# A change to a kernel

A Trainium2 kernel in Tile. Each change is traced through the code before it is run; then its result is given, and at the end why.

## The inputs

From the reference program:

~~~python
kernel_name = 'mk_conv_seq_d4_conv_nhwc64_106bd7'
~~~

The reference program's inputs, by name, type and shape:

~~~text
x: float32 [4, 64, 64, 64]
L0_conv_Wq: float32 [64, 64]
L0_conv_bq: float32 [64]
L0_conv_Wk: float32 [64, 64]
L0_conv_bk: float32 [64]
L0_conv_Wv: float32 [64, 64]
L0_conv_bv: float32 [64]
L0_conv_gamma: float32 [1]
L1_conv_ln1_g: float32 [64]
L1_conv_ln1_b: float32 [64]
L1_conv_pw1_w: float32 [64, 256]
L1_conv_pw1_b: float32 [256]
L1_conv_dw_w: float32 [3, 3, 1, 256]
L1_conv_dw_b: float32 [256]
L1_conv_sca_w: float32 [128, 128]
L1_conv_sca_b: float32 [128]
L1_conv_pw2_w: float32 [128, 64]
L1_conv_pw2_b: float32 [64]
L1_conv_beta: float32 [1, 1, 1, 64]
L1_conv_ln2_g: float32 [64]
L1_conv_ln2_b: float32 [64]
L1_conv_pw3_w: float32 [64, 256]
L1_conv_pw3_b: float32 [256]
L1_conv_pw4_w: float32 [128, 64]
L1_conv_pw4_b: float32 [64]
L1_conv_gamma: float32 [1, 1, 1, 64]
L3_conv_g_W: float32 [64, 32]
L3_conv_g_b: float32 [32]
L3_conv_phi_W: float32 [64, 32]
L3_conv_phi_b: float32 [32]
L3_conv_theta_W: float32 [64, 32]
L3_conv_theta_b: float32 [32]
L3_conv_w_W: float32 [32, 64]
L3_conv_w_b: float32 [64]
L3_conv_gamma: float32 [64]
L3_conv_beta: float32 [64]
~~~

## The kernel

This version passes the check below. Parts that the changes do not touch are left out, as marked.

~~~python
from contextlib import ExitStack
import concourse.bass as bass
import concourse.tile as tile
from concourse import mybir
from concourse.masks import make_identity
from concourse._compat import with_exitstack
F32 = mybir.dt.float32
AF = mybir.ActivationFunctionType
ALU = mybir.AluOpType
AX = mybir.AxisListType
PSUM = bass.MemoryType.PSUM
@with_exitstack
def general_path(ctx: ExitStack, tc: tile.TileContext, a: dict, out: bass.AP):
    nc = tc.nc
    B, H, W, C = a["x"].shape
    N = H * W
    assert (B, H, W, C) == (4, 64, 64, 64)
    EPS1, EPS3 = 1e-6, 1e-3
    const = ctx.enter_context(tc.tile_pool(name="const", bufs=1))
    keep = ctx.enter_context(tc.tile_pool(name="keep", bufs=1))
    big = ctx.enter_context(tc.tile_pool(name="big", bufs=3))
    xp = ctx.enter_context(tc.tile_pool(name="xp", bufs=3))
    wk = ctx.enter_context(tc.tile_pool(name="wk", bufs=8))
    vp = ctx.enter_context(tc.tile_pool(name="vp", bufs=1))
    sm = ctx.enter_context(tc.tile_pool(name="sm", bufs=3))
    pp = ctx.enter_context(tc.tile_pool(name="pp", bufs=2, space=PSUM))
    pa = ctx.enter_context(tc.tile_pool(name="pa", bufs=2, space=PSUM))
    def new_ps():
        return pp.tile([128, 1024], F32, tag="ps", name="ps")
    def new_acc():
        return pa.tile([128, 1024], F32, tag="acc", name="acc")
    def new_wk():
        return wk.tile([128, 1024], F32, tag="wk", name="wk")
    def new_big():
        return big.tile([128, 66 * 66], F32, tag="big", name="big")
    def new_x():
        return xp.tile([128, 32 * 65], F32, tag="x", name="x")[:, 0:2048]
    def new_xp():
        t = xp.tile([128, 32 * 65], F32, tag="x", name="x")
        return t.rearrange("p (w h) -> p w h", h=65)
    mm = nc.tensor.matmul
    act = nc.scalar.activation
    stt = nc.vector.scalar_tensor_tensor
    xr = keep.tile([128, 2, N], F32, name="xr")
    wy = keep.tile([128, 2, W, C], F32, name="wy")
    for bp in range(2):
        src = a["x"][2 * bp : 2 * bp + 2].rearrange("b h w c -> (b h) (w c)")
# ... lines 48 to 50 left out
    ident = const.tile([128, 128], F32, name="ident")
    make_identity(nc, ident)
    jmat = const.tile([128, 128], F32, name="jmat")
# ... lines 54 to 56 left out
    cmat = const.tile([128, 128], F32, name="cmat")
    nc.vector.tensor_sub(cmat, ident, jmat)
    bnmat = const.tile([128, 128], F32, name="bnmat")
    nc.gpsimd.memset(bnmat, 1.0 / (B * N))
    ones = const.tile([128, 64], F32, name="ones")
    nc.gpsimd.memset(ones, 1.0)
    eps1 = const.tile([128, 1], F32, name="eps1")
    nc.gpsimd.memset(eps1, EPS1)
    eps3 = const.tile([128, 1], F32, name="eps3")
# ... lines 66 to 83 left out
    rows = const.tile([n_rows, 128], F32, name="rows")
# ... lines 85 to 97 left out
    vec = const.tile([128, n_rows], F32, name="vec")
    ps = new_ps()
# ... lines 100 to 104 left out
    def V(nm, i=0, lo=0, hi=128):
        k = col[nm] + i
        return vec[lo:hi, k : k + 1]
    gam0 = const.tile([128, 1], F32, name="gam0")
# ... lines 109 to 111 left out
    def bcast_rows(nm):
        n = a[nm].shape[0]
        t = const.tile([128, n], F32, name="bc_" + nm)
        nc.gpsimd.dma_start(
            out=t, in_=a[nm].rearrange("(o n) -> o n", o=1).to_broadcast([128, n])
        )
        return t
# ... lines 119 to 123 left out
    def load2(nm):
        n = a[nm].shape[1]
        t = const.tile([128, n], F32, name="w_" + nm)
        for d in range(2):
            nc.gpsimd.dma_start(out=t[64 * d : 64 * d + 64, :], in_=a[nm])
        return t
# ... lines 130 to 133 left out
    def doubled(nm):
        n = a[nm].shape[1]
        t = const.tile([128, 2, 64], F32, name="d_" + nm)
        if n < 64:
            nc.gpsimd.memset(t, 0.0)
        for d in range(2):
            for e in range(2):
                nc.gpsimd.dma_start(out=t[64 * d : 64 * d + 64, e, 0:n], in_=a[nm])
        return t.rearrange("p e n -> p (e n)")
# ... lines 143 to 146 left out
    sca = const.tile([128, 128], F32, name="sca")
    nc.gpsimd.dma_start(out=sca, in_=a["L1_conv_sca_w"])
    pw2 = const.tile([128, C], F32, name="pw2")
    nc.gpsimd.dma_start(out=pw2, in_=a["L1_conv_pw2_w"])
    pw4 = const.tile([128, C], F32, name="pw4")
    nc.gpsimd.dma_start(out=pw4, in_=a["L1_conv_pw4_w"])
    www = const.tile([128, 65], F32, name="www")
# ... lines 154 to 157 left out
    diag = const.tile([128, 9, 128], F32, name="diag")
    for k in range(9):
        nc.vector.tensor_scalar_mul(diag[:, k, :], ident, V("L1_conv_dw_w", 2 * k))
    pwb = const.tile([128, 2, 2], F32, name="pwb")
# ... lines 162 to 164 left out
        ps = new_ps()
# ... lines 166 to 168 left out
    resb = const.tile([128, 2], F32, name="resb")
# ... lines 170 to 184 left out
    def tok(x, s, j):
        if len(x.shape) == 3:
            return x[64 * s : 64 * s + 64, bass.ts(j, 8), 0:64]
        return x[64 * s : 64 * s + 64, bass.ts(j, 512)]
    def layer0(x):
# ... lines 190 to 198 left out
        v = vp.tile([128, 32, C], F32, tag="v", name="v")
# ... lines 200 to 215 left out
        before = None
        for t in range(33):
            now = None
            if t < 32:
                e = [new_wk() for _ in range(4)]
                nmx = sm.tile([128, 4], F32, tag="nmx", name="nmx")
                sums = sm.tile([128, 4], F32, tag="sums", name="sums")
                vq = sm.tile([128, 4, C], F32, tag="vq", name="vq")
# ... lines 224 to 248 left out
            if now:
                nm = sm.tile([128, 1], F32, tag="nm", name="nm")
                nc.vector.tensor_reduce(nm, nmx, AX.X, ALU.min)
                wr = sm.tile([128, 4], F32, tag="wr", name="wr")
                act(wr, nmx, AF.Exp, bias=nm, scale=-1.0)
                tot = sm.tile([128, 1], F32, tag="tot", name="tot")
                prod = sm.tile([128, 4], F32, tag="prod", name="prod")
                stt(prod, sums, 1.0, wr, ALU.mult, ALU.mult, accum_out=tot)
                rec = sm.tile([128, 1], F32, tag="rec", name="rec")
# ... lines 258 to 288 left out
    def layer1(x):
# ... lines 290 to 316 left out
        ysum = sm.tile([128, 4], F32, tag="ysum", name="ysum")
# ... lines 318 to 347 left out
        ytot = sm.tile([128, 1], F32, tag="ytot", name="ytot")
        nc.vector.tensor_reduce(ytot, ysum, AX.X, ALU.add)
        ps = new_ps()
        mm(ps[:, 0:1], sca, ytot, start=True, stop=True)
        ch = sm.tile([128, 1], F32, tag="ch", name="ch")
        nc.vector.tensor_scalar(ch, ps[:, 0:1], 1.0 / N, V("L1_conv_sca_b"), ALU.mult, ALU.add)
        pw2s = sm.tile([128, C], F32, tag="pw2s", name="pw2s")
# ... lines 355 to 397 left out
    def neg_max(nmr, lhs, rhs, chunks):
        mx = sm.tile([128, 8, 4], F32, tag="mx", name="mx")
# ... lines 400 to 405 left out
        nm = sm.tile([128, 8], F32, tag="nm8", name="nm8")
        nc.vector.tensor_reduce(nm, mx, AX.X, ALU.max, negate=True)
        ps = new_ps()
        nc.tensor.transpose(ps[0:8, 0:128], nm, ident)
        nc.vector.tensor_copy(nmr, ps[0:8, 0:128])
    def layer2(x, b):
# ... lines 412 to 421 left out
        def maxima(ib):
            nmr = sm.tile([8, 128], F32, tag="nmr", name="nmr")
            neg_max(
                nmr,
                lambda r, ic: ko[0:64, bass.ts(ic, 128)],
                lambda r, jc: ko[0:64, bass.ts(jc, 512)],
                range(8 * ib, 8 * ib + 8),
            )
            nc.sync.dma_start(
                out=qm[64:65, bass.ts(ib, 1024)].rearrange("o (t n) -> o t n", t=8), in_=nmr
            )
# ... lines 433 to 480 left out
    def layer3(b):
# ... lines 482 to 502 left out
        gx = vp.tile([128, 32, 33], F32, tag="gx", name="gx")
# ... lines 504 to 519 left out
        def maxima(nb):
            nmr = sm.tile([8, 128], F32, tag="nmr", name="nmr")
# ... lines 522 to 534 left out
        for nb in range(4):
# ... lines 536 to 570 left out
            for r in range(2):
# ... lines 572 to 576 left out
                rec = sm.tile([128, 8], F32, tag="rec8", name="rec8")[p0 : p0 + 64, :]
# ... lines 578 to 592 left out
    def channel_mean(src):
        ps = new_ps()
        for bp in range(2):
            part = sm.tile([128, C], F32, tag="part", name="part")
            nc.vector.tensor_reduce(part, src(bp).rearrange("p w c -> p c w"), AX.X, ALU.add)
            mm(ps[:, 0:C], bnmat, part, start=bp == 0, stop=bp == 1)
        return ps[:, 0:C]
    mean = const.tile([128, C], F32, name="mean")
    nc.vector.tensor_copy(mean, channel_mean(lambda bp: wy[:, bp]))
    def squares(bp):
        nc.vector.tensor_sub(wy[:, bp], wy[:, bp], mean.unsqueeze(1).to_broadcast([128, W, C]))
        t = new_big()[:, 0:N].rearrange("p (w c) -> p w c", c=C)
        act(t, wy[:, bp], AF.Square)
        return t
    scale = const.tile([128, C], F32, name="scale")
    act(scale, channel_mean(squares), AF.Sqrt, bias=eps3)
# ... lines 609 to 621 left out
LO, HI = 1e-26, 1e26
@with_exitstack
def fast_path(ctx: ExitStack, tc: tile.TileContext, a: dict, out: bass.AP, bad):
    nc = tc.nc
    B, H, W, C = a["x"].shape
    N = H * W
    assert (B, H, W, C) == (4, 64, 64, 64)
    EPS1, EPS3 = 1e-6, 1e-3
    const = ctx.enter_context(tc.tile_pool(name="const", bufs=1))
    keep = ctx.enter_context(tc.tile_pool(name="keep", bufs=1))
    big = ctx.enter_context(tc.tile_pool(name="big", bufs=5))
    ep = ctx.enter_context(tc.tile_pool(name="ep", bufs=6))
    tp = ctx.enter_context(tc.tile_pool(name="tp", bufs=2))
    xn = ctx.enter_context(tc.tile_pool(name="xn", bufs=1))
    sm = ctx.enter_context(tc.tile_pool(name="sm", bufs=2))
    pp = ctx.enter_context(tc.tile_pool(name="pp", bufs=3, space=PSUM))
    pa = ctx.enter_context(tc.tile_pool(name="pa", bufs=2, space=PSUM))
    PW = 65
    def new_ps(name="ps"):
        return pp.tile([128, 1024], F32, tag="ps", name=name)
    def new_acc(name="acc"):
        return pa.tile([128, 512], F32, tag="acc", name=name)
    def new_e(name="e"):
        return ep.tile([128, 2048], F32, tag="e", name=name)
    def new_t(name="t"):
        return tp.tile([128, 1024], F32, tag="t", name=name)
    def new_big(name):
        return big.tile([128, 4096], F32, tag="big", name=name)
    def new_pad(name="pad"):
        return big.tile([128, 66 * PW + 2], F32, tag="pad", name=name, bufs=1)
    mm = nc.tensor.matmul
    act = nc.scalar.activation
    stt = nc.vector.scalar_tensor_tensor
    X = keep.tile([128, B, 2048], F32, name="X")
    by_rows = "h (p q w) c -> p h q (w c)"
    rows_x = []
    def fetch_x(b, queues):
        if b % 2 == 0:
            fetch_x.both = new_big("xr")
        t = fetch_x.both[:, bass.ts(b % 2, 2048)].rearrange("p (q n) -> p q n", n=128)
        src = a["x"][b].rearrange(by_rows, p=2, q=16)
        for g in range(2):
            for p in range(2):
                (queues[p] if b == 0 else queues[g]).dma_start(
                    out=t[64 * p : 64 * p + 64, bass.ts(g, 8)], in_=src[p, :, bass.ts(g, 8)]
                )
        rows_x.append(t)
    qk = const.tile([64, 128], F32, name="qk")
# ... lines 670 to 672 left out
    bq = const.tile([64, 1], F32, name="bq")
    nc.sync.dma_start(out=bq, in_=a["L0_conv_bq"].rearrange("(n o) -> n o", o=1))
    gam0 = const.tile([128, 1], F32, name="gam0")
# ... lines 676 to 678 left out
    ident = const.tile([128, 128], F32, name="ident")
    make_identity(nc, ident)
    def blocks(nm, weight, n_out, places, width):
        t = const.tile([128, width], F32, name=nm)
        nc.gpsimd.memset(t, 0.0)
        for s, o in places:
            nc.gpsimd.dma_start(out=t[64 * s : 64 * s + 64, o : o + n_out], in_=a[weight])
        return t
    wv = blocks("wv", "L0_conv_Wv", 64, [(0, 0), (1, 64)], 128)
    def bcast_rows(nm):
        n = a[nm].shape[0]
        t = const.tile([128, n], F32, name="bc_" + nm)
        nc.gpsimd.dma_start(
            out=t, in_=a[nm].rearrange("(o n) -> o n", o=1).to_broadcast([128, n])
        )
        return t
# ... lines 695 to 723 left out
    vec = const.tile([128, n_rows], F32, name="vec")
    for b in range(1, B):
        fetch_x(b, (nc.sync, nc.sync))
    def V(nm, i=0, lo=0, hi=128):
        k = col[nm] + i
        return vec[lo:hi, k : k + 1]
    gb = bcast_rows("L3_conv_g_b")
    pw1 = blocks("pw1", "L1_conv_pw1_w", 256, [(0, 0), (1, 0)], 256)
    sca = const.tile([128, 128], F32, name="sca")
    nc.gpsimd.dma_start(out=sca, in_=a["L1_conv_sca_w"])
    pw2 = const.tile([128, C], F32, name="pw2")
    nc.gpsimd.dma_start(out=pw2, in_=a["L1_conv_pw2_w"])
    pw3 = blocks("pw3", "L1_conv_pw3_w", 256, [(0, 0), (1, 0)], 256)
    pw4 = const.tile([128, C], F32, name="pw4")
# ... lines 738 to 741 left out
    wo = const.tile([128, C], F32, name="wo")
    for k in range(4):
        nc.gpsimd.dma_start(out=wo[32 * k : 32 * k + 32, :], in_=a["L3_conv_w_W"])
    wq = const.tile([128, 128], F32, name="wq")
    bqk = const.tile([128, 1], F32, name="bqk")
    cmat = const.tile([128, 128], F32, name="cmat")
    nc.gpsimd.memset(cmat, 0.0)
    jsel = const.tile([128, 32], F32, name="jsel")
# ... lines 750 to 753 left out
    eps1 = const.tile([128, 1], F32, name="eps1")
    nc.gpsimd.memset(eps1, EPS1)
    eps3 = const.tile([128, 1], F32, name="eps3")
    nc.gpsimd.memset(eps3, EPS3)
    ones = const.tile([128, 64], F32, name="ones")
    nc.gpsimd.memset(ones, 1.0)
    half = const.tile([128, 256], F32, name="half")
    pwb = const.tile([128, 2, 2], F32, name="pwb")
    resb = const.tile([128, 2], F32, name="resb")
    def fold_qk():
        ps = new_ps()
# ... lines 765 to 771 left out
        ps = new_ps()
# ... lines 773 to 781 left out
        ps = new_ps()
# ... lines 783 to 785 left out
        ps = new_ps()
# ... lines 787 to 797 left out
        ps = new_ps()
# ... lines 799 to 811 left out
    sums0 = const.tile([128, B, 32], F32, name="sums0")
    sums2 = const.tile([128, B, 32], F32, name="sums2")
    inv3 = const.tile([128, 2 * B + 1], F32, name="inv3")
    bst = const.tile([128, B, 2, 2, 6], F32, name="bst")
    def load_x(b):
        for g in range(2):
            ps = new_ps()
            for i in range(8):
                nc.tensor.transpose(ps[:, bass.ts(i, 128)], rows_x[b][:, 8 * g + i, :], ident)
            (nc.vector.tensor_copy if g else nc.scalar.copy)(X[:, b, bass.ts(g, 1024)], ps)
            yield 3.0
    def tok(x, s, j):
        return x[64 * s : 64 * s + 64, bass.ts(j, 512)]
    items, due = [], {}
    def at(i, fn):
        due.setdefault(i, []).append(fn)
    class Lane:
        def __init__(self):
            self.now, self.next, self.gens = 0.0, 0.0, []
        def add(self, *gens):
            if not self.gens:
                self.next = self.now
            self.gens += gens
        def step(self):
            try:
                self.next = max(self.next, self.now - 8.0) + next(self.gens[0])
            except StopIteration:
                self.gens.pop(0)
        def tick(self, us):
            self.now += us
            while self.gens and self.next <= self.now:
                self.step()
        def drain(self):
            while self.gens:
                self.step()
# ... lines 847 to 850 left out
    def project0(b):
# ... lines 852 to 856 left out
        for j, w in once if b else ((0, "q"), (0, "v"), (1, "q"), (2, "q"), (1, "v"), (3, "q")):
            ps = new_ps()
            if w == "once":
                for o in range(2):
                    for s in range(2):
# ... lines 862 to 864 left out
                        )
                qs = m.q.rearrange("p (s n) -> p s n", s=2)
                for o in range(2):
                    own, other = slice(64 * o, 64 * o + 64), slice(64 - 64 * o, 128 - 64 * o)
                    n = bass.ts(2 * j + o, 512)
                    nc.vector.tensor_scalar_add(
                        qs[own, :, n], ps[own, :].rearrange("p (s n) -> p s n", s=2), bqk[own, :]
                    )
                    nc.sync.dma_start(out=qs[other, :, n], in_=qs[own, :, n])
            elif w == "q":
                for o in range(0, 128, 64):
                    for s in range(2):
# ... lines 877 to 880 left out
                for s in range(2):
                    nc.vector.tensor_scalar_add(
                        m.q[:, 2048 * s + 512 * j : 2048 * s + 512 * j + 512], ps[:, bass.ts(s, 512)], bqk
                    )
            else:
                for i in range(8):
                    mm(ps[:, bass.ts(i, 128)], x[:, bass.ts(8 * j + i, 128)], wv, start=True, stop=True)
                for s in range(2):
# ... lines 889 to 892 left out
                    )
            yield 3.4
    def layer0(b):
        x, m, first = X[:, b], im[b], len(items)
        tiles = {}
        def scores(t):
            es = [new_e() for _ in range(2)]
            zs = sm.tile([128, 4], F32, tag="zs", name="zs", bufs=4)
            vq = sm.tile([128, C], F32, tag="vq", name="vq", bufs=4)
            for g in range(4):
                ps = new_ps()
                for c in range(2):
                    for r in range(2):
                        rows_ = slice(64 * r, 64 * r + 64)
                        mm(
                            ps[64 * c : 64 * c + 64, bass.ts(r, 512)],
# ... lines 909 to 911 left out
                act(
                    es[g // 2][:, bass.ts(g % 2, 1024)], ps, AF.Exp, bias=SHIFT0,
                    accum_out=zs[:, g : g + 1],
                )
            tiles[t] = es, vq, zs
        def scale(t):
            es, vq, zs = tiles[t]
            tot = sums0[:, b, t : t + 1]
            nc.vector.tensor_reduce(tot, zs, AX.X, ALU.add)
            rec = sm.tile([128, 1], F32, tag="rec", name="rec")
            nc.vector.reciprocal(rec, tot)
            nc.vector.tensor_scalar_mul(vq, m.v[:, t, :], rec)
        def products(p, half):
            accs = [new_acc() for _ in range(2)]
            for t in (2 * p, 2 * p + 1):
                es, vq, _ = tiles[t]
                for g in range(2):
                    for r in range(2):
                        mm(
                            accs[g][64 * r : 64 * r + 64, :], vq,
                            es[half][:, 1024 * g + 512 * r : 1024 * g + 512 * r + 512],
                            start=t == 2 * p, stop=t == 2 * p + 1,
                        )
            for g in range(2):
                cols = bass.ts(2 * half + g, 512)
                stt(
                    (x if p == 15 else m.y)[:, cols], accs[g], gam0,
                    (m.y if p else x)[:, cols], ALU.mult, ALU.add,
                )
        for t in range(32):
            items.append((lambda t=t: scores(t), 3.6))
        for p in range(16):
            for half in range(2):
                at(first + 2 * p + 2 + half, lambda p=p, half=half: products(p, half))
        for t in range(32):
            at(first + t, lambda t=t: scale(t))
    def norm(x, y):
        sq = [new_t("sq"), new_t("sq")]
        for i in range(2):
            act(sq[i], x[:, bass.ts(i, 1024)], AF.Square)
        yield 4.0
        ps = new_ps()
        for i, src in enumerate(((x, x), (sq[0], sq[1]))):
            for j in range(4):
                c = 512 * j if i == 0 else 512 * (j % 2)
                mm(
                    ps[32 * j : 32 * j + 32, bass.ts(i, 512)], jsel, src[j // 2][:, c : c + 512],
                    start=True, stop=True,
                )
        t = new_t()
        act(t[:, 0:512], ps[:, 0:512], AF.Square)
        stt(t[:, 0:512], t[:, 0:512], -1.0, ps[:, 512:1024], ALU.mult, ALU.add)
        yield 5.0
        act(t[:, 0:512], t[:, 0:512], AF.Ln, bias=eps1)
        act(t[:, 512:1024], t[:, 0:512], AF.Exp, scale=-0.5)
        yield 4.0
        for j in range(4):
            for h in range(2):
# ... lines 970 to 973 left out
                )
        yield 14.0
        for jp in range(2):
            cols = bass.ts(jp, 1024)
            nc.vector.tensor_mul(y[:, cols], y[:, cols], x[:, cols])
            yield 1.8
    def layer1(b):
        x = X[:, b]
        def pointwise(ps, w, r, src, j):
            for o in range(0, 128, 64):
                for s in range(2):
                    mm(
                        ps[o : o + 64, bass.ts(s, 512)],
                        w[64 * s : 64 * s + 64, 128 * r + o : 128 * r + o + 64],
                        tok(src, s, j), start=True, stop=True,
                    )
        y = xn.tile([128, 2048], F32, tag="xn", name="xn")
        yield from norm(x, y)
        yg = new_big("yg")
        yw = yg.rearrange("c (s q p h) -> c p q s h", s=2, p=2, h=H)
        ysum = sm.tile([128, 8], F32, tag="ysum", name="ysum")
# ... lines 995 to 1038 left out
        ytot = sm.tile([128, 1], F32, tag="ytot", name="ytot")
        nc.vector.tensor_reduce(ytot, ysum, AX.X, ALU.add)
        yield 5.0
        ps = new_ps()
        mm(ps[:, 0:1], sca, ytot, start=True, stop=True)
        ch = sm.tile([128, 1], F32, tag="ch", name="ch")
        nc.vector.tensor_scalar(ch, ps[:, 0:1], 1.0 / N, V("L1_conv_sca_b"), ALU.mult, ALU.add)
        pw2s = sm.tile([128, C], F32, tag="pw2s", name="pw2s", bufs=1)
# ... lines 1047 to 1060 left out
        z = xn.tile([128, 2048], F32, tag="xn", name="xn")
# ... lines 1062 to 1092 left out
    def layer2(b):
        x, m, first = X[:, b], im[b], len(items)
        xw = x.rearrange("p (w h) -> p w h", h=H)
        m.ph = None
        m.zs = sm.tile([128, 32, 4], F32, tag="zs2", name="zs2")
        es, acc = {}, {}
        quads = ((0, 0), (1, 0), (0, 1), (1, 1))
        def scores(n):
            ib = n // 8
            for jb in range(4 * (n % 8), 4 * (n % 8) + 4):
                ps = new_ps()
                for r, c in quads:
                    rows_ = slice(64 * r, 64 * r + 64)
                    mm(
                        ps[64 * c : 64 * c + 64, bass.ts(r, 512)],
# ... lines 1108 to 1112 left out
                es[n, jb] = e[:, bass.ts(jb % 2, 1024)]
                act(es[n, jb], ps, AF.Exp, bias=SHIFT2, accum_out=m.zs[:, jb, ib : ib + 1])
        def products(n):
            ib = n // 8
            if n % 8 == 0:
                acc[0], acc[1] = new_acc(), new_acc()
            for jb in range(4 * (n % 8), 4 * (n % 8) + 4):
                for r, c in quads:
                    rows_ = slice(64 * r, 64 * r + 64)
                    mm(
                        acc[r][64 * c : 64 * c + 64, :], xw[rows_, jb, :],
                        es[n, jb][rows_, bass.ts(c, 512)], start=jb == 0, stop=jb == 31,
                    )
            if n % 8 == 7:
                if m.ph is None:
                    m.ph = new_big("ph")
                nc.scalar.copy(m.ph[:, 2048:2560], acc[0])
                nc.vector.tensor_add(m.ph[:, 2048:2560], m.ph[:, 2048:2560], acc[1])
        def turn(ib):
            ps = new_ps()
            for i in range(4):
                nc.tensor.transpose(
                    ps[:, bass.ts(i, 128)], m.ph[:, 2048 + 128 * i : 2176 + 128 * i], ident
                )
            nc.vector.tensor_copy(
                m.ph[:, bass.ts(ib, 512)].rearrange("p (r q h) -> p q r h", r=2, q=4),
                ps[:, 0:512].rearrange("p (q r h) -> p q r h", q=4, r=2),
            )
        for n in range(32):
            items.append((lambda n=n: scores(n), 4.6))
            at(first + n + 1, lambda n=n: products(n))
            if n % 8 == 7:
                at(first + n + 2, lambda n=n: turn(n // 8))
    def close2(b):
        x, m = X[:, b], im[b]
        nc.vector.tensor_reduce(sums2[:, b, :], m.zs, AX.X, ALU.add)
        rz = sm.tile([128, 32], F32, tag="rz2", name="rz2")
        nc.vector.reciprocal(rz, sums2[:, b, :])
        for i in range(4):
            d = m.ph[:, bass.ts(i, 512)].rearrange("p (w h) -> p w h", h=H)
            nc.vector.tensor_mul(d, d, rz[:, bass.ts(i, 8)].unsqueeze(2).to_broadcast([128, 8, H]))
            xs = x[:, bass.ts(i, 512)]
            nc.vector.tensor_add(xs, xs, m.ph[:, bass.ts(i, 512)])
            yield 2.0 if i < 3 else 6.0
    wys, early = {}, []
    def open3(b):
        x, m = X[:, b], im[b]
        m.tg = new_big("tg")
        m.th = m.tg[:, 0:1024]
        m.gx = m.tg[:, 1024:2048].rearrange("p (t d) -> p t d", d=32)
        ps = new_ps()
        for nb in range(2):
            for jj in range(2):
                for s in range(2):
                    k = 2 * s + jj
                    mm(
                        ps[32 * k : 32 * k + 32, bass.ts(nb, 512)], thw[64 * s : 64 * s + 64, :],
                        tok(x, s, 2 * nb + jj), start=True, stop=True,
                    )
        nc.vector.tensor_scalar_add(m.th, ps, V("L3_conv_theta_b"))
        yield 3.5
        ps, own = new_ps(), m.tg[:, 2048:3072].rearrange("p (s n) -> p s n", s=2)
        for j in range(4):
            for s in range(2):
                mm(
                    ps[32 * j : 32 * j + 32, bass.ts(s, 512)], phw[64 * s : 64 * s + 64, :],
                    tok(x, s, j), start=True, stop=True,
                )
        nc.vector.tensor_scalar_add(own, ps.rearrange("p (s n) -> p s n", s=2), V("L3_conv_phi_b"))
        keys = m.ph[:, 0:N].rearrange("p (s n) -> p s n", s=2)
        for j in range(4):
            for k in range(4):
                nc.sync.dma_start(
                    out=keys[32 * k : 32 * k + 32, :, bass.ts(j, 512)],
                    in_=own[32 * j : 32 * j + 32, :, :],
                )
        yield 3.5
        ps = new_ps()
        for t in range(16):
            mm(ps[:, bass.ts(t, 64)], x[:, bass.ts(t, 128)], gw, start=True, stop=True)
        for s in range(2):
            nc.vector.tensor_add(
                m.gx[:, bass.ts(s, 16), :],
                ps.rearrange("p (t s d) -> p t s d", s=2, d=32)[:, :, s, :],
                gb.unsqueeze(1).to_broadcast([128, 16, 32]),
            )
        yield 3.5
    def layer3(b):
        m, first, last = im[b], len(items), b == B - 1
        es, st = {}, {}
        def scores(n):
            nb, mc = n // 32, n % 32
            e = es[n] = new_e()
            tiles = [new_ps(), new_ps()]
            for kp in range(2):
                for c in range(2):
                    for i in range(2):
                        rows_ = slice(64 * kp + 32 * i, 64 * kp + 32 * i + 32)
                        mm(
                            tiles[kp][64 * c : 64 * c + 64, bass.ts(i, 512)],
                            m.ph[rows_, 128 * mc + 64 * c : 128 * mc + 64 * c + 64],
                            m.th[rows_, bass.ts(nb, 512)], start=True, stop=True,
                        )
            for kp in range(2):
                act(e[:, bass.ts(kp, 1024)], tiles[kp], AF.Exp)
        def products(n):
            nb, mc = n // 32, n % 32
            e, esum = es[n], m.tg[:, 2048:4096]
            if mc == 0:
                st["y"] = new_acc()
            if mc % 10 == 9 or (last and n >= 62):
                if mc == 9:
                    st["z"] = new_acc("accz")
                for k in range(4):
                    mm(
                        st["z"][32 * k : 32 * k + 32, :], ones[:, 0:32], e[:, bass.ts(k, 512)],
                        start=mc == 9, stop=False,
                    )
            elif mc == 1:
                nc.vector.tensor_add(esum, es[n - 1], e)
            elif mc:
                nc.vector.tensor_add(esum, esum, e)
            if last and n == 63:
                sums()
            for k in range(4):
                mm(
                    st["y"][32 * k : 32 * k + 32, :], m.gx[:, mc, :], e[:, bass.ts(k, 512)],
                    start=mc == 0, stop=mc == 31,
                )
            if mc == 31 and not (last and n == 63):
                st["yz"] = new_t("yz")
                nc.scalar.copy(st["yz"][:, 0:512], st["y"])
        def sums():
            for k in range(4):
                mm(
                    st["z"][32 * k : 32 * k + 32, :], ones[:, 0:32],
                    m.tg[:, 2048 + 512 * k : 2560 + 512 * k], start=False, stop=True,
                )
        def totals(nb):
            sums()
            yz, z = st["yz"], st["z"]
            t = new_t("inv")
            r, d = t[:, 0:512], t[:, 512:1024]
            act(r, z, AF.Ln)
            act(r, r, AF.Exp, scale=-1.0)
            nc.vector.tensor_mul(d, z, r)
            stt(d, d, -2.0, r, ALU.add, ALU.mult, accum_out=inv3[:, 2 * b + nb : 2 * b + nb + 1])
            stt(yz[:, 0:512], d, -1.0, yz[:, 0:512], ALU.mult, ALU.mult)
        def project(yz, ps, c0, cols):
            for k in range(4):
                s, jj = k // 2, k % 2
                mm(
                    ps[64 * s : 64 * s + 64, 512 * jj : 512 * jj + c0], wo[32 * k : 32 * k + 32, :],
                    yz[32 * k : 32 * k + 32, cols], start=True, stop=True,
                )
        def close(nb):
            if b % 2 == 0 and nb == 0:
                wys["pair"] = new_big("wy") if b else new_pad("wy")
            if nb == 0:
                wys[b] = wys["pair"][:, bass.ts(b % 2, 2048)]
            ps = new_ps()
            project(st["yz"], ps, 512, slice(0, 512))
            wy = wys[b][:, bass.ts(nb, 1024)]
            act(wy, ps, AF.Identity, bias=V("L3_conv_w_b"))
            for i in range(2):
                nc.vector.bn_stats(bst[:, b, nb, i, :], wy[:, bass.ts(i, 512)])
        def close_last():
            yz, inv, wy = new_t("yz"), new_t("inv"), wys[b][:, 1024:2048].rearrange("p (j n) -> p j n", j=2)
            for i in range(2):
                r = inv[:, bass.ts(i, 256)]
                act(r, st["z"][:, bass.ts(i, 256)], AF.Ln)
                act(r, r, AF.Exp, scale=-1.0)
            early.append(begin_out(0))
            for i in range(2):
                cols, r, d = bass.ts(i, 256), inv[:, bass.ts(i, 256)], inv[:, 512 + 256 * i : 768 + 256 * i]
                nc.vector.tensor_mul(d, st["z"][:, cols], r)
                k = 2 * b + 1 + i
                stt(d, d, -2.0, r, ALU.add, ALU.mult, accum_out=inv3[:, k : k + 1])
                stt(yz[:, cols], d, -1.0, st["y"][:, cols], ALU.mult, ALU.mult)
                ps = new_ps()
                project(yz, ps, 256, cols)
                act(
                    wy[:, :, cols], ps.rearrange("p (j n) -> p j n", j=2)[:, :, 0:256],
                    AF.Identity, bias=V("L3_conv_w_b"),
                )
            for i in range(2):
                nc.vector.bn_stats(bst[:, b, 1, i, :], wy[:, :, bass.ts(i, 256)])
        for n in range(64):
            items.append((lambda n=n: scores(n), 1.0))
            at(first + n + 2, lambda n=n: products(n))
            if last and n == 63:
                at(first + n + 2, close_last)
            elif n % 32 == 31:
                at(first + n + (2 if n == 63 and b < 2 else 4), lambda n=n: totals(n // 32))
                at(first + n + 8, lambda n=n: close(n // 32))
    conv_from, misc_from, misc_to = {}, {}, {}
    for b in range(B):
        if b:
            misc_to[len(items)] = True
        layer0(b)
        if b + 1 < B:
            gens = [load_x(i) for i in range(1, B)] if b == 0 else []
            misc_from[32 * b + 16] = gens + [project0(b + 1)]
        conv_from[32 * b + 34] = layer1(b)
    misc_from[112] = [features2(0)]
    for b in range(B):
        misc_to[len(items)] = True
        f = len(items)
        layer2(b)
        more = [features2(b + 1)] if b + 1 < B else []
        if b == 0:
            misc_from[f + 16] = more
        else:
            misc_from[f + 3] = [close2(b - 1), open3(b - 1)]
            misc_from[f + 22] = more
# ... lines 1328 to 1333 left out
    def run():
        nc.scalar.preload_act_table_set("natural_log_exp_and_others")
        fold, loads, first = fold_qk(), load_x(0), project0(0)
        next(fold)
        next(loads)
        next(fold)
        next(first)
        next(loads)
        misc.add(first)
        conv_from[3] = setup()
        for i in range(max(max(due) + 1, len(items))):
# ... lines 1345 to 1351 left out
            if i < len(items):
                fn, us = items[i]
                fn()
            for lane in (conv, misc):
                lane.tick(us)
            for fn in due.get(i, []):
                fn()
            for lane in (conv, misc):
                lane.tick(us)
    def begin_out(i):
        b, g = i // 2, i % 2
        ps = new_ps("out")
        for k in range(8):
            mm(
                ps[:, bass.ts(k, 128)], X[:, b, 1024 * g + 128 * k : 1024 * g + 128 * k + 128], ident,
                start=k % 4 == 0, stop=False,
            )
        return ps
    def finish():
        early.append(begin_out(1))
        mv = sm.tile([128, 2], F32, tag="mv", name="mv")
# ... lines 1373 to 1377 left out
        mean = sm.tile([128, 4], F32, tag="mean", name="mean")
        nc.vector.tensor_copy(mean[:, 0:3], acc[:, 0:3])
        stt(mean[:, 3:4], mean[:, 2:3], mean[:, 2:3], mean[:, 1:2], ALU.mult, ALU.add)
        rstd = sm.tile([128, 1], F32, tag="rstd", name="rstd")
        act(rstd, mean[:, 3:4], AF.Ln, bias=eps3)
        act(rstd, rstd, AF.Exp, scale=-0.5)
        mg = sm.tile([128, 1], F32, tag="mg", name="mg")
        stt(mg, mean[:, 0:1], -1.0, V("L3_conv_gamma"), ALU.mult, ALU.mult)
        scale = sm.tile([128, 1], F32, tag="scale", name="scale")
        nc.vector.tensor_mul(scale, rstd, V("L3_conv_gamma"))
        shift = sm.tile([128, 1], F32, tag="shift", name="shift")
# ... lines 1389 to 1393 left out
        def part(i):
            return X[:, i // 2, bass.ts(i % 2, 1024)], wys[i // 2][:, bass.ts(i % 2, 1024)]
        def end_out(i):
            for k in range(8):
                mm(
                    early[i][:, bass.ts(k, 128)], part(i)[1][:, bass.ts(k, 128)], dscale,
                    start=False, stop=k % 4 == 3,
                )
        def store(i, o):
            dst = out[i // 2].rearrange(by_rows, p=2, q=16)[:, :, bass.ts(i % 2, 8)]
            if i < E:
                for p in range(2):
                    nc.sync.dma_start(
                        out=dst[p].rearrange("h q n -> h (q n)"), in_=o[64 * p : 64 * p + 64, 0:1024]
                    )
            else:
                nc.sync.dma_start(out=dst.rearrange("p h q n -> h p (q n)"), in_=o[:, 0:1024])
        def add_shift(i):
            o = new_e("o")
            if i == 0:
                nc.vector.tensor_copy(shifts, acc2[:, 0:128])
            nc.vector.tensor_add(
                o[:, 0:1024].rearrange("p (k n) -> p k n", n=128),
                early[i].rearrange("p (k n) -> p k n", n=128),
                shifts.unsqueeze(1).to_broadcast([128, 8, 128]),
            )
            store(i, o)
        def by_p(x):
            return x.rearrange("c (q p h) -> c q p h", p=2, h=H)
        E, os, pss = len(early), {}, {}
        def add(i):
            os[i] = new_e("o")
            xs, ws = part(i)
            nc.vector.tensor_add(
                os[i][:, 1024:2048].rearrange("c (q h p) -> c q p h", p=2, h=H), by_p(xs), by_p(ws)
            )
        def turn_out(i):
            pss[i] = new_ps()
            for k in range(8):
                nc.tensor.transpose(
                    pss[i][:, bass.ts(k, 128)], os[i][:, 1024 + 128 * k : 1152 + 128 * k], ident
                )
        for i in range(E, 2 * B):
            act(part(i)[1], part(i)[1], AF.Identity, bias=shift, scale=scale)
        end_out(0)
        acc2 = new_acc()
# ... lines 1440 to 1446 left out
        for i in range(E, 2 * B):
# ... lines 1448 to 1450 left out
            if i < 2 * B - 1:
                nc.scalar.copy(os[i][:, 0:1024], pss[i])
            else:
                check_sums(mv)
                nc.vector.tensor_copy(os[i][:, 0:512], pss[i][:, 0:512])
                nc.scalar.copy(os[i][:, 512:1024], pss[i][:, 512:1024])
            store(i, os[i])
    def check_sums(mv):
        vals = [
            (sums0.rearrange("p b t -> p (b t)"), LO, HI),
            (sums2.rearrange("p b t -> p (b t)"), LO, HI),
            (inv3, -1.0 / LO, 0.0),
            (mv[:, 1:2], 0.0, HI),
        ]
        good = sm.tile([128, 4], F32, tag="good", name="good")
        total = 0
        for i, (v, lo, hi) in enumerate(vals):
            n = v.shape[1]
            total += 128 * n
            t = new_t("inside")
            nc.vector.tensor_scalar(t[:, 0:n], v, lo, None, ALU.is_ge)
            stt(t[:, 0:n], v, hi, t[:, 0:n], ALU.is_le, ALU.mult, accum_out=good[:, i : i + 1])
        acc = new_acc()
        mm(acc[0:1, 0:4], ones[:, 0:1], good, start=True, stop=True)
        cnt = sm.tile([1, 1], F32, tag="cnt", name="cnt")
        nc.vector.tensor_reduce(cnt, acc[0:1, 0:4], AX.X, ALU.add)
        nc.vector.tensor_scalar(bad, cnt, -1.0, float(total), ALU.mult, ALU.add)
# ... lines 1478 to 1481 left out
def conv_seq_kernel(ctx: ExitStack, tc: tile.TileContext, a: dict, out: bass.AP):
    nc = tc.nc
    flag = ctx.enter_context(tc.tile_pool(name="flag", bufs=1))
    bad = flag.tile([1, 1], mybir.dt.int32, name="bad")
    fast_path(tc, a, out, bad)
    n_bad = nc.values_load(bad[0:1, 0:1], min_val=0, max_val=1 << 20)
    with tc.If(n_bad > 0):
        general_path(tc, a, out)
_INS = [
# ... lines 1491 to 1494 left out
    "L3_conv_g_W", "L3_conv_g_b", "L3_conv_phi_W", "L3_conv_phi_b", "L3_conv_theta_W", "L3_conv_theta_b",
    "L3_conv_w_W", "L3_conv_w_b", "L3_conv_gamma", "L3_conv_beta",
]
_OUTS = [((4, 64, 64, 64), "float32")]
def kernel(**inputs):
# ... lines 1500 to 1503 left out
    from concourse.bass_utils import run_bass_kernel_spmd as _run
    nc = _bacc.Bacc("TRN2", target_bir_lowering=False, num_devices=1)
    arrays, args = {}, {}
    for name in _INS:
        v = _np.ascontiguousarray(inputs[name])
        arrays[f"in_{name}_dram"] = v
        args[name] = nc.dram_tensor(
            f"in_{name}_dram", v.shape, _mybir.dt.from_np(v.dtype), kind="ExternalInput"
        ).ap()
    outs = [
        nc.dram_tensor(f"out_{i}_dram", shape, _mybir.dt.from_np(_np.dtype(dtype)), kind="ExternalOutput").ap()
# ... lines 1515 to 1521 left out
~~~

## The check

Each version is built for the chip and then run in the instruction-level simulator with its race detector on. The run must end, and the outputs must be finite and agree with the reference within bounds. A version can fail by a data race, a semaphore race, a deadlock, NaN or inf, wrong values, a read of memory that it has not written, or a refusal by the build. The simulator fills memory that was never written with NaN and refuses most reads of bytes that still belong to an earlier tile. Tile gives a tile its slot at its first write; tiles of one tag take their slots in the order in which the code first writes them, while other ready work may be reordered; a deadlock over slots is found when the kernel is built.

## Change 1, to the kernel above

~~~diff
--- before.py
+++ after.py
@@ -867,9 +867,11 @@
                 for o in range(2):
                     own, other = slice(64 * o, 64 * o + 64), slice(64 - 64 * o, 128 - 64 * o)
                     n = bass.ts(2 * j + o, 512)
-                    nc.vector.tensor_scalar_add(
-                        qs[own, :, n], ps[own, :].rearrange("p (s n) -> p s n", s=2), bqk[own, :]
-                    )
+                    src = ps[own, :].rearrange("p (s n) -> p s n", s=2)
+                    if o:
+                        act(qs[own, :, n], src, AF.Identity, bias=bqk[own, :])
+                    else:
+                        nc.vector.tensor_scalar_add(qs[own, :, n], src, bqk[own, :])
                     nc.sync.dma_start(out=qs[other, :, n], in_=qs[own, :, n])
             elif w == "q":
                 for o in range(0, 128, 64):
@@ -949,7 +951,7 @@
         sq = [new_t("sq"), new_t("sq")]
         for i in range(2):
             act(sq[i], x[:, bass.ts(i, 1024)], AF.Square)
-        yield 4.0
+        yield 5.0
         ps = new_ps()
         for i, src in enumerate(((x, x), (sq[0], sq[1]))):
             for j in range(4):
@@ -1155,6 +1157,8 @@
             nc.vector.tensor_add(xs, xs, m.ph[:, bass.ts(i, 512)])
             yield 2.0 if i < 3 else 6.0
     wys, early = {}, []
+    small = {}
+    held = []
     def open3(b):
         x, m = X[:, b], im[b]
         m.tg = new_big("tg")
@@ -1213,20 +1217,26 @@
                             m.ph[rows_, 128 * mc + 64 * c : 128 * mc + 64 * c + 64],
                             m.th[rows_, bass.ts(nb, 512)], start=True, stop=True,
                         )
-            for kp in range(2):
-                act(e[:, bass.ts(kp, 1024)], tiles[kp], AF.Exp)
+            for fn in small.get((first + n, "PE"), []):
+                fn()
+            act(e[:, 0:1024], tiles[0], AF.Exp)
+            held.append(lambda: act(e[:, 1024:2048], tiles[1], AF.Exp))
+            if not (mc == 1 and (nb or last)):
+                held.pop()()
+            for fn in small.get((first + n, "ACT"), []):
+                fn()
         def products(n):
             nb, mc = n // 32, n % 32
             e, esum = es[n], m.tg[:, 2048:4096]
             if mc == 0:
                 st["y"] = new_acc()
-            if mc % 10 == 9 or (last and n >= 62):
-                if mc == 9:
+            if mc in (13, 20, 27 if n < 61 else 29) or (last and n >= 62):
+                if mc == 13:
                     st["z"] = new_acc("accz")
                 for k in range(4):
                     mm(
                         st["z"][32 * k : 32 * k + 32, :], ones[:, 0:32], e[:, bass.ts(k, 512)],
-                        start=mc == 9, stop=False,
+                        start=mc == 13, stop=False,
                     )
             elif mc == 1:
                 nc.vector.tensor_add(esum, es[n - 1], e)
@@ -1242,22 +1252,30 @@
             if mc == 31 and not (last and n == 63):
                 st["yz"] = new_t("yz")
                 nc.scalar.copy(st["yz"][:, 0:512], st["y"])
+                if held:
+                    held.pop()()
         def sums():
             for k in range(4):
                 mm(
                     st["z"][32 * k : 32 * k + 32, :], ones[:, 0:32],
                     m.tg[:, 2048 + 512 * k : 2560 + 512 * k], start=False, stop=True,
                 )
-        def totals(nb):
-            sums()
-            yz, z = st["yz"], st["z"]
-            t = new_t("inv")
+        def invert(cols):
+            t = st["inv"] = st.get("inv") or new_t("inv")
+            act(t[:, cols], st["z"][:, cols], AF.Ln)
+        def invert2(cols):
+            act(st["inv"][:, cols], st["inv"][:, cols], AF.Exp, scale=-1.0)
+        def newton(nb):
+            yz, z, t = st["yz"], st["z"], st.pop("inv")
             r, d = t[:, 0:512], t[:, 512:1024]
-            act(r, z, AF.Ln)
-            act(r, r, AF.Exp, scale=-1.0)
             nc.vector.tensor_mul(d, z, r)
             stt(d, d, -2.0, r, ALU.add, ALU.mult, accum_out=inv3[:, 2 * b + nb : 2 * b + nb + 1])
             stt(yz[:, 0:512], d, -1.0, yz[:, 0:512], ALU.mult, ALU.mult)
+        def totals(nb):
+            sums()
+            invert(slice(0, 512))
+            invert2(slice(0, 512))
+            newton(nb)
         def project(yz, ps, c0, cols):
             for k in range(4):
                 s, jj = k // 2, k % 2
@@ -1265,11 +1283,42 @@
                     ps[64 * s : 64 * s + 64, 512 * jj : 512 * jj + c0], wo[32 * k : 32 * k + 32, :],
                     yz[32 * k : 32 * k + 32, cols], start=True, stop=True,
                 )
-        def close(nb):
+        def open_wy(nb):
             if b % 2 == 0 and nb == 0:
                 wys["pair"] = new_big("wy") if b else new_pad("wy")
             if nb == 0:
                 wys[b] = wys["pair"][:, bass.ts(b % 2, 2048)]
+        def project_half(nb, jj):
+            if jj == 0:
+                open_wy(nb)
+            for s in range(2):
+                k = 2 * s + jj
+                mm(
+                    st["z"][64 * s : 64 * s + 64, :], wo[32 * k : 32 * k + 32, :],
+                    st["yz"][32 * k : 32 * k + 32, 0:512], start=True, stop=True,
+                )
+        def take(nb, jj, i):
+            wy = wys[b][:, 1024 * nb + 512 * jj + 256 * i : 1024 * nb + 512 * jj + 256 * i + 256]
+            act(wy, st["z"][:, bass.ts(i, 256)], AF.Identity, bias=V("L3_conv_w_b"))
+            if i:
+                nc.vector.bn_stats(
+                    bst[:, b, nb, jj, :], wys[b][:, 1024 * nb + 512 * jj : 1024 * nb + 512 * jj + 512]
+                )
+        def spread(n):
+            nb = n // 32
+            at(first + n + 4, sums)
+            for m, kind, fn in (
+                (5, "ACT", lambda: invert(slice(0, 256))), (6, "ACT", lambda: invert(slice(256, 512))),
+                (7, "ACT", lambda: invert2(slice(0, 256))), (8, "ACT", lambda: invert2(slice(256, 512))),
+                (9, "ACT", lambda: newton(nb)),
+                (12, "PE", lambda: project_half(nb, 0)), (12, "ACT", lambda: take(nb, 0, 0)),
+                (13, "ACT", lambda: take(nb, 0, 1)),
+                (14, "PE", lambda: project_half(nb, 1)), (14, "ACT", lambda: take(nb, 1, 0)),
+                (15, "ACT", lambda: take(nb, 1, 1)),
+            ):
+                small.setdefault((first + n + m, kind), []).append(fn)
+        def close(nb):
+            open_wy(nb)
             ps = new_ps()
             project(st["yz"], ps, 512, slice(0, 512))
             wy = wys[b][:, bass.ts(nb, 1024)]
@@ -1302,9 +1351,11 @@
             at(first + n + 2, lambda n=n: products(n))
             if last and n == 63:
                 at(first + n + 2, close_last)
+            elif n == 63 and b < 2:
+                at(first + n + 2, lambda: totals(1))
+                at(first + n + 8, lambda: close(1))
             elif n % 32 == 31:
-                at(first + n + (2 if n == 63 and b < 2 else 4), lambda n=n: totals(n // 32))
-                at(first + n + 8, lambda n=n: close(n // 32))
+                spread(n)
     conv_from, misc_from, misc_to = {}, {}, {}
     for b in range(B):
         if b:
@@ -1451,10 +1502,10 @@
             if i < 2 * B - 1:
                 nc.scalar.copy(os[i][:, 0:1024], pss[i])
             else:
-                check_sums(mv)
                 nc.vector.tensor_copy(os[i][:, 0:512], pss[i][:, 0:512])
                 nc.scalar.copy(os[i][:, 512:1024], pss[i][:, 512:1024])
             store(i, os[i])
+        check_sums(mv)
     def check_sums(mv):
         vals = [
             (sums0.rearrange("p b t -> p (b t)"), LO, HI),
~~~

### Trace

1. Hunks in order.
- project0: for `o == 1` the bias add moves to ScalarE; `ps[64:128]`, `qs`, `bqk`.
- norm: `yield 4.0` becomes 5.0; conv lane pacing.
- New `small` and `held`, shared by all batches.
- layer3 scores: `small` hooks; the second Exp is deferred at `mc == 1 and (nb or last)`; tags `ps` (3 slots), `e` (6).
- products: `st["z"]` opens at mc 13; tag `acc` (2 slots, one bank each).
- products: `held.pop()` after the `yz` copy; `totals` split into invert, invert2, newton; tag `t` (2 slots).
- open_wy, project_half, take, spread: projection through `st["z"]`; `wys`, `bst`.
- Scheduling: totals/close for n = 63 with b < 2, otherwise `spread(n)`.
- finish: `check_sums(mv)` moves after the store loop.

2. project0. `act(..., AF.Identity, bias=bqk[own, :])` reads PSUM and writes SBUF on partitions 64 to 127 with a pointer bias, all legal for ScalarE. VectorE reads partitions 0 to 63 of the same two banks. The Trainium skill, "PSUM — Partial Sum Buffer", states that different quadrants of a bank run clean. Tile also serialises same-bank pairs of two engines within a tile. The value is unchanged.

3. Item spacing. The loop calling `layer3(b)` (lines 1328 to 1333) is left out. The `misc_from[f + 3]` lines place close2 and open3 of b = 0, 1, 2 during layer2(b + 1). Whether layer3(b) is followed by layer2 or by layer3(b + 1) is not printed. For b = 2, `spread(63)` hangs its hooks on items first + 68 to 78, which run only inside a layer3 `scores`; `small` keys are global item numbers, so they match if layer3(3) starts at first + 64.

4. Is every held Exp popped? In `run`, the item goes first, then `due`. products(31) is due at first + 33, right after scores(33), which has mc = 1, nb = 1. The Exp is held, products(31) copies `yz`, then pops. products(33), the reader of `e[:, 1024:2048]`, comes at first + 35. For `last`, scores(1) is held; products(63) of b = 2 is due at first + 65, which is item 1 of b = 3 under the spacing of step 3. It has mc = 31 and is not last, so it pops. `tiles` and `e` are locals of that call, so the lambda binds correctly.

5. `ps` slots while held. Between scores(33) and the pop stand two lane ticks and products(31), which allocates no `ps`. A lane tile taken there waits on `tiles[0]` or an earlier tile, whose Exp is already issued; the held Exp follows only the `yz` copy, which needs PE work of products(31). A lane taking two `ps` tiles in that tick could be tighter; lines 1345 to 1351 are left out.

6. Is each `e` summed once? With mc = 0 folded in at mc = 1, esum takes the mc not sent to PE. nb = 0: mc 13, 20, 27 go to PE. nb = 1: mc 27 is n = 59 < 61, so PE; mc 29 is n = 61, where the tuple holds 29, so PE as well. n = 60 (mc 28) goes to esum. For last, n = 62 and 63 go to PE. The branches are exclusive; `start=mc == 13` falls on the first matmul of each quadrant. For last n = 63, `sums()` follows the final esum add at n = 60.

7. esum reuse. `sums` is due at first + 35, as is products(33), which overwrites esum at mc = 1. `spread(31)` registers during n = 31, before n = 33 registers, so `sums` is issued first. This equals the old `+ 4`.

8. Timeline of `spread(31)`, offsets from first: invert 36, 37; invert2 38, 39; newton 40; project_half(0) and take 43; take 44; project_half(1) and take 45; take 46. The new `st["z"]` is made by products(45), due at 47. Every hook sees the old z, by one step. For b = 2, n = 63: hooks at items 4 to 14 of b = 3, in b = 2's own `st`; b = 3 opens its z at item 15.

9. `acc` slots. Old y is last read by the `yz` copy at 33; new y is first written at 34 (products(32)) and takes that slot. Old z is last read at 46; new z is written at 47. Two tiles are live at most. At the b = 2/3 boundary the same holds: copy at item 1, y at item 2, z freed at 14, taken at 15. With totals(1) at first + 65 both are released in that step, `due` order being products(63) then totals.

10. invert. `st.get("inv") or new_t("inv")`: the first call allocates; the second evaluates the truth of a tile, and how the builder treats that is not printed. Columns 0:256 and 256:512 are written by Ln, then by Exp, before newton reads 0:512; `d` is written by `tensor_mul` first. `st.pop("inv")` clears it for the next block, and totals runs the same path.

11. `t` slots. `yz` lives from 33 to 45, `inv` from 36 to 40: two tiles, as before, but for longer. A third `t` tile from norm in the conv lane during this window could block. Those lanes start at `32 * b + 34`, the last at item 130; whether they are drained before layer3 is in left-out lines. `yield 5.0` only delays the statistics matmuls after the squares; the allocation order inside norm is the same.

12. project_half bank rule. For jj = 0, k = 0 and 2: row tiles 0 and 64, outputs on partitions 0:64 and 64:128 of one bank. In the passing `project`, k = 0 and k = 2 both write columns 0:512 of bank 0 with these same partitions, k = 1 between them. The PSUM page gives the collision as per bank and quadrant; these two write quadrants 0, 1 and 2, 3. The Tiling quotation there warns more broadly that different row tiles may not share a bank at once, and the two are now adjacent on PE. The measured fault needs a shared quadrant, which is absent, so a conflict is possible only under the broader wording.

13. Reuse of z. project_half(0) overwrites z after newton's `tensor_mul(d, z, r)`; Tile orders this write after the read. `start=True` covers all 512 columns on all 128 partitions. take(0, 1) at 44 precedes project_half(1) at 45 in the code. The wy columns 1024·nb + 512·jj + 256·i match the old layout, where jj chose the 512-column half. `bn_stats` runs at i = 1, after both halves, into `bst[:, b, nb, jj, :]`.

14. Names. The `for m, kind, fn` loop is local to `spread` and leaves layer3's `m` alone. open_wy runs once per nb; `wys[b]` is set at nb = 0. The `wy` allocation moves from 39 to 43.

15. check_sums now follows the last store; its inputs are all written earlier, and `bad` is still written before `values_load`.

16. Weighing. No fault is certain on the printed lines. The possible ones are the adjacent row-tile matmuls of step 12, the truth test of step 10, and slot pressure in steps 5 and 11. The riskiest new access is project_half writing `st["z"]`; the slice `64 * s : 64 * s + 64` keeps the quadrants disjoint, and `if mc == 13` opens the next z only after the last take. The forecast is a pass.

Verdict before the run: it passes the check (chance of passing: 66 in 100).

### Result

The version passed the check. It also gave the right result on a Trainium2 chip.

## Why change 1 passed

A near version read memory that it had not written, or went out of bounds:

~~~text
RuntimeError: Attempt to read data for sbuf tensor wy_11190 (id: 1019) accessed memory that's potentially conflicting with
  - wy_11148 (line 651, id: 1016)
~~~

From that version to this one:

~~~diff
--- before.py
+++ after.py
@@ -1290,5 +1290,6 @@
                 wys[b] = wys["pair"][:, bass.ts(b % 2, 2048)]
         def project_half(nb, jj):
-            open_wy(nb)
+            if jj == 0:
+                open_wy(nb)
             for s in range(2):
                 k = 2 * s + jj
~~~

The fragile place is `open_wy`, which allocates: `wys["pair"] = new_big("wy") if b else new_pad("wy")` for even `b` at `nb == 0`. `close` ran these lines once per block; `spread` calls `project_half` twice, so `if jj == 0:` keeps it at one tile.

Without that line, `project_half(0, 1)` makes a second `wy` tile and rebinds `wys[b]`. The two `take(0, 0, i)` calls have already written columns 0:512 into the first tile. The second receives 512:1024 and the later blocks, never 0:512.

The message's line counts to the `return` of `new_pad`, so this is b = 0. That tag has `bufs=1`, so wy_11190 takes the slot of wy_11148, and columns 0:512 still belong to the older tile. The message does not name the reader; it is likely the first matmul of `end_out(0)`, which reads `part(0)[1]`, columns 0:1024 of `wys[0]`. `bn_stats` at `jj == 1` reads only 512:1024 and is clean.

The rule comes from the message and the check: most reads of bytes that still belong to an earlier tile are refused. No chip run of the near version is shown. For b = 2 the second `new_big` tile likewise never has its 0:512 written.

With the guard, four `take` calls fill each 1024-column block that `spread` closes, all in one tile; `close(1)` and `close_last` fill the others.

The trace in hindsight. Step 14 held the deciding fact, "open_wy runs once per nb", but did not quote `if jj == 0:` or say that a second call allocates a new tile; step 16 left it out of the ranking. Steps 4 and 6 to 9 recount correctly.

Steps 3, 5 and 11 rested on left-out lines, step 10 on unprinted builder behaviour. The result settles them: the hooks ran, no slot deadlock arose at build, and `st.get("inv") or new_t("inv")` worked. The adjacent row-tile matmuls of step 12 stand in the passing version; the chip run gave the right result with them.

To carry over. When one closing function is split into hooks that run several times per block, count the calls of any helper that allocates a tile and rebinds a name. Check that every column read later under that name was written into that same tile.
